# A change to a kernel

A Trainium2 kernel in raw Bass. Each change is traced through the code before it is run; then its result is given, and at the end why.

## The inputs

From the reference program:

~~~python
kernel_name = 'mk_dlrm_tower_d1_rec_r8_7ae8a9'
~~~

The reference program's inputs, by name, type and shape:

~~~text
dense_ctx: float32 [512, 16]
ids: int32 [512, 26]
tbl_0: float32 [1250, 32]
tbl_1: float32 [1000, 32]
tbl_2: float32 [1000, 32]
tbl_3: float32 [12500, 32]
tbl_4: float32 [12500, 32]
tbl_5: float32 [125000, 32]
tbl_6: float32 [12500, 32]
tbl_7: float32 [125000, 32]
tbl_8: float32 [1250, 32]
tbl_9: float32 [1000, 32]
tbl_10: float32 [1000, 32]
tbl_11: float32 [1000, 32]
tbl_12: float32 [125000, 32]
tbl_13: float32 [125000, 32]
tbl_14: float32 [12500, 32]
tbl_15: float32 [1250, 32]
tbl_16: float32 [1000, 32]
tbl_17: float32 [125000, 32]
tbl_18: float32 [1000, 32]
tbl_19: float32 [1000, 32]
tbl_20: float32 [1000, 32]
tbl_21: float32 [125000, 32]
tbl_22: float32 [12500, 32]
tbl_23: float32 [125000, 32]
tbl_24: float32 [12500, 32]
tbl_25: float32 [12500, 32]
W_top1: float32 [272, 512]
b_top1: float32 [512]
W_top2: float32 [512, 256]
b_top2: float32 [256]
W_top3: float32 [256, 1]
L0_rec_W1: float32 [128, 26, 26]
L0_rec_b1: float32 [128]
L0_rec_W2: float32 [128, 128, 26]
L0_rec_b2: float32 [128]
~~~

## The kernel

This version passes the check below. Parts that the changes do not touch are left out, as marked.

~~~python
import concourse.bass as bass
from concourse import mybir
from contextlib import ExitStack
P = 128
BATCH, FIELDS, EMB, HID = 512, 26, 32, 128
DENSE, TOP1, TOP2 = 16, 512, 256
TILES = BATCH // P
QUADS = P // EMB
STEPS = P // QUADS
def tri(m):
    return m * (m + 1) // 2
A, CUT = 14, 9
NB = FIELDS - A
AA0, BB0 = 1, 1 + tri(CUT)
ROWS0 = BB0 + tri(NB)
MID = tri(A) - tri(CUT)
ROWS1 = MID + A
PAIRS = ROWS0 + ROWS1
HALF = 64
SINGLES0, SINGLES1 = FIELDS + 1, FIELDS - CUT + 1
COLS = FIELDS + 2
SHORT = 5
LONG = SINGLES0 - SHORT
NEW = 6
SLOTS = SINGLES0 + NEW
UPPER = SHORT + NEW
Z1_ONE, Z1_MIX = 0, SLOTS
WSLOTS = SLOTS + 2
MIX = [(A, A + 8), (A + 8, FIELDS)]
MIX_ROWS = [8 * A, (NB - 8) * A + MID]
TOP = FIELDS - SHORT
BELOW = TOP - A
NM = A - CUT
MM, LM = ROWS0, ROWS0 + tri(NM)
XU = ROWS0 + MID
SQ = XU + NB * A
TRI = SQ + SHORT * BELOW
FW0, FW = SQ, TRI + tri(BELOW)
HIGH = BB0 + tri(SHORT)
KEPT = BB0
FIRST, STRIDE, LOOK, RUN = 1, 9, 2, 2
LOOKUPS = [FIRST + STRIDE * i + r for i in range(LOOK) for r in range(RUN)]
NL = len(LOOKUPS)
VOCAB, WAYS = 1000, 4
VP = VOCAB // (2 * WAYS)
GROUPS = [(0, 9), (9, 14), (21, 26), (16, 21), (14, 16)]
NG = len(GROUPS)
TURN = 4
TURNS = STEPS // TURN
def bb_row(z):
    return BB0 + tri(FIELDS - 1 - z)
def mm_row(m):
    return tri(NM) - tri(A - m)
def slot(f):
    return f + 1
def mid_cols(c0, c1):
    out = []
    if c0 < 15:
        out.append((c0, min(c1, 15), c0 + SLOTS - 15, 0))
    if c1 > 15:
        out.append((max(c0, 15), c1, max(c0, 15) + 7, HALF))
    return out
def program(nc, ids, tables, dense, W1, b1, W2, b2, Wt1, bt1, Wt2, bt2, Wt3, y):
    f32, i32, bf16 = mybir.dt.float32, mybir.dt.int32, mybir.dt.bfloat16
    ALU, ACT = mybir.AluOpType, mybir.ActivationFunctionType
    ctx = ExitStack()
    with ctx:
        def sb(name, shape, dt=f32):
            return ctx.enter_context(nc.sbuf_tensor(name, shape, dt))
        def ps(name):
            return ctx.enter_context(nc.psum_tensor(name, [P, 512], f32))
        def sem(name):
            return ctx.enter_context(nc.semaphore(name))
        idx = sb("idx", [P, TILES, FIELDS], i32)
        rows = sb("rows", [P, TILES, FIELDS * EMB])
        eT = sb("eT", [P, STEPS, FIELDS])
        FK = FW - KEPT
        region1 = sb("region1", [P, max(FIELDS * FK, STEPS * PAIRS)])
        F = region1[:, 0:FIELDS * FK].rearrange("p (j n) -> p j n", n=FK)
        pairs = [sb("pairs", [P, STEPS, PAIRS])[:, :, :],
                 region1[:, 0:STEPS * PAIRS].rearrange("p (s r) -> p s r", r=PAIRS)]
        e_diag = [sb(f"e_diag{n}", [P, STEPS, QUADS, COLS])[:, :, :, :] for n in (0, 1)]
        region2 = sb("region2", [P, WSLOTS * P])
        w2 = region2[:, 0:HID * FIELDS].rearrange("p (i j) -> p i j", j=FIELDS)
        WT = region2[:, :].rearrange("p (s h) -> p s h", h=P)
# ... lines 86 to 91 left out
        T = region3[:, :].rearrange("p (i s n) -> p i s n", i=2, n=P)
# ... lines 93 to 102 left out
        L = sb("L", [P, NB + 1, P])
        gmix = sb("gmix", [P, 2, P])
        w1 = sb("w1", [P, FIELDS, FIELDS])
        S = sb("S", [P, FW])
        region6 = sb("region6", [P, FIELDS * FIELDS])
        pair_sum = region6[:, :].rearrange("p (l m) -> p l m", m=FIELDS)
        yrow = region6[0:1, 0:BATCH].rearrange("o (q s t) -> o q s t", s=STEPS, t=TILES)
        ident = sb("ident", [P, P])
        wt1 = sb("wt1", [P, 2, TOP1])
        wt1d = sb("wt1d", [DENSE, TOP1])
        region5 = sb("region5", [P, TOP1 // P * TOP2])
        table = region5[:, 0:NL * 2 * WAYS * EMB].rearrange("p (i g c) -> p i g c", i=NL, g=2)
# ... lines 115 to 121 left out
        def ps_two(name):
            return ctx.enter_context(nc.psum_tensor(name, [P, 2, 512], f32))
        p_t1, p_zh = ps_two("p_t1"), ps_two("p_zh")
        p_t = [[ps("p_t00"), ps("p_t01")], [p_t1[:, 0, :], p_t1[:, 1, :]]]
        p_z2, p_h1, p_x, p_w = p_zh[:, 0, :], p_zh[:, 1, :], ps("p_x"), ps("p_w")
        p_w2 = [p_t[0][0], p_t[0][1], p_w, p_x]
        p_f = [p_t1, p_zh]
        p_wt = [p_t[0][0], p_w, p_x, p_t[1][0]]
        p_over, p_rows = p_t[1] + [p_z2, p_h1], [p_x, p_w, p_x, p_h1]
        ids_in, w1_in, w2_in, b1_in, small_in, dense_in, top_in = map(
            sem, ("ids_in", "w1_in", "w2_in", "b1_in", "small_in", "dense_in", "top_in"))
        field_in = [[sem(f"field_in{t}_{g}") for g in range(NG)] for t in range(TILES)]
        ident_zero, ident_ready = sem("ident_zero"), sem("ident_ready")
        diag_zero = [sem("diag_zero0"), sem("diag_zero1")]
        static_ready = [sem("static_ready0"), sem("static_ready1")]
        table_in, wsym_zero = sem("table_in"), sem("wsym_zero")
        count_made, count_ready, split, way_ready, over_ready, which_ready, ident_b_ready = map(
            sem, ("count_made", "count_ready", "split", "way_ready", "over_ready", "which_ready", "ident_b_ready"))
        over_done, hot_ready, look_done, chosen_ready, rows_ready = map(
            sem, ("over_done", "hot_ready", "look_done", "chosen_ready", "rows_ready"))
        dense_t, dense_saved = sem("dense_t"), sem("dense_saved")
        w2t_done, w2t_saved = sem("w2t_done"), sem("w2t_saved")
        s_sum, s_diag, s_ready, s_ready_dve = sem("s_sum"), sem("s_diag"), sem("s_ready"), sem("s_ready_dve")
        f_done, f_saved = sem("f_done"), sem("f_saved")
        high_two, mid_first, high_first, low_first, wsym_z1, wsym_ready = map(
            sem, ("high_two", "mid_first", "high_first", "low_first", "wsym_z1", "wsym_ready"))
        wt_done = sem("wt_done")
        wt_saved = [sem("wt_saved_act"), sem("wt_saved_dve")]
        et_ready, ep_ready, pairs_ready, diag_ready = map(sem, ("et_ready", "ep_ready", "pairs_ready", "diag_ready"))
        t_done = [sem("t0_done"), sem("t1_done")]
        t_saved = [sem("t0_saved"), sem("t1_saved")]
        mix_in = [sem(f"mix_in{t}") for t in range(TILES)]
        z1_done, z2_done, z_saved = map(sem, ("z1_done", "z2_done", "z_saved"))
# ... lines 155 to 159 left out
        WT_BANKS = -(-WSLOTS // 4)
        SMALL = 4
        MOVES = 3
        LAST = TILES - 1
        SLICES = [(25, 26), (23, 25), (21, 23), (19, 21), (17, 19), (15, 17), (14, 15), (13, 14), (11, 13),
                  (9, 11), (8, 9), (6, 8), (4, 6), (2, 4), (0, 2)]
        def f_count(j):
            return sum(1 for j0, j1 in SLICES if j1 > j)
        def h1_sum(c):
            return p_h1[:, c * P:(c + 1) * P] if c < 2 else p_z2[:, (c - 1) * P:c * P]
        def h2_sum(t, c):
            return p_w[:, 0:P] if t == LAST and c else p_x[:, (c + 1) * P:(c + 2) * P]
        def e_psum(t):
            bank = p_w if t else p_t[0][1]
            return bank[:, :].rearrange("p (b f) -> p b f", b=STEPS)
        PSUM_FIELDS = 512 // STEPS
        def gathered(g):
            return [f for f in range(*GROUPS[g]) if f not in LOOKUPS]
        def columns(k):
            return slice(k * TURN * QUADS, (k + 1) * TURN * QUADS)
        block = ctx.enter_context(nc.Block())
        @block.sync
        def _(sp):
            sp.dma_start(idx[:, :, :], ids.rearrange("(p t) f -> p t f", t=TILES)).then_inc(ids_in, 16)
            sp.dma_start(region2[:, 0:HID * FIELDS], W2.rearrange("h i j -> h (i j)")).then_inc(w2_in, 16)
            for i, f in enumerate(LOOKUPS):
                sp.dma_start(table[0:VP, i, :, :], tables[f].rearrange("(p g c) k -> p g (c k)", g=2, c=WAYS)
                              ).then_inc(table_in, 16)
            sp.dma_start(dense_rows[:, :, :], dense.rearrange("(p t) d -> p t d", t=TILES)).then_inc(dense_in, 16)
            sp.wait_ge(w2_in, 16)
            sp.wait_ge(table_in, 16 * NL)
            sp.dma_start(bias[:, 0:1], b1.unsqueeze(1), allow_slow_non_contiguous=True).then_inc(small_in, 16)
            sp.dma_start(bias[:, 1:2], b2.unsqueeze(1), allow_slow_non_contiguous=True).then_inc(small_in, 16)
            sp.dma_start(bias[:, 2:6], bt1.rearrange("(c p) -> p c", p=P),
                         allow_slow_non_contiguous=True).then_inc(small_in, 16)
            sp.dma_start(bias[:, 6:8], bt2.rearrange("(c p) -> p c", p=P),
                         allow_slow_non_contiguous=True).then_inc(small_in, 16)
            sp.dma_start(wt1[:, :, :], Wt1[0:2 * P, :].rearrange("(c p) n -> p c n", p=P)).then_inc(top_in, 16)
            sp.dma_start(wt1d[:, :], Wt1[2 * P:2 * P + DENSE, :]).then_inc(top_in, 16)
            sp.dma_start(wt3[:, :], Wt3.rearrange("(c p) o -> p (c o)", p=P),
                         allow_slow_non_contiguous=True).then_inc(top_in, 16)
            sp.wait_ge(look_done, TILES)
            sp.dma_start(wt2[:, :, :], Wt2.rearrange("(c p) n -> p c n", p=P)).then_inc(top_in, 16)
            for t in range(TILES):
                sp.wait_ge(t_saved[1], TURNS * (t + 1))
                if t:
                    sp.wait_ge(z1_done, t)
                for part, (c0, c1) in enumerate(MIX):
                    sp.dma_start(gmix[0:(c1 - c0) * A, part, :],
                                 L[MID:ROWS1, c0 - A:c1 - A, :]).then_inc(mix_in[t], 16)
                sp.dma_start(gmix[MIX_ROWS[1] - MID:MIX_ROWS[1], 1, :], L[0:MID, NB, :]).then_inc(mix_in[t], 16)
            sp.wait_ge(y_saved, TILES)
            sp.dma_start(y.rearrange("b o -> o b"), yrow[:, :, :, :].rearrange("o q s t -> o (q s t)")
                         ).then_inc(out_done, 16)
            sp.wait_ge(out_done, 16)
        @block.gpsimd
        def _(pool):
            nc.gpsimd.memset(ident[:, :], 0.0).then_inc(ident_zero, 1)
            pool.wait_ge(ident_zero, 1)
            nc.gpsimd.affine_select(out=ident[:, :], in_=ident[:, :], compare_op=ALU.not_equal, fill=1.0,
                                    base=0, pattern=[[-1, P]], channel_multiplier=1).then_inc(ident_ready, 1)
            nc.gpsimd.iota(count_i[:, 0:2], [[1, 2]], base=0, channel_multiplier=2).then_inc(count_made, 1)
            nc.gpsimd.iota(count_i[:, 2:2 + WAYS], [[1, WAYS]], base=0, channel_multiplier=0).then_inc(count_made, 1)
            pool.wait_ge(ids_in, 16)
            for t in range(TILES):
                for g in range(NG):
                    for f in gathered(g):
                        pool.indirect_dma_start(
                            rows[:, t, f * EMB:(f + 1) * EMB], None, tables[f],
                            bass.IndirectOffsetOnAxis(ap=idx[:, t, f:f + 1], axis=0),
                        ).then_inc(field_in[t][g], 16)
        @block.scalar
        def _(act):
            act.dma_start(w1[:, :, :], W1).then_inc(w1_in, 16)
            act.dma_start(S[:, 0:1], b1.unsqueeze(1), allow_slow_non_contiguous=True).then_inc(b1_in, 16)
            def spread(t, g):
                f0, f1 = GROUPS[g]
                act.wait_ge(et_ready, NG * t + g + 1)
                if g == 0:
                    if t < 2:
                        act.wait_ge(static_ready[t], 2)
                    else:
                        act.wait_ge(t_done[1], TURNS * (t - 1))
                if f0 < A:
                    nc.scalar.copy(pairs[t % 2][:, :, ROWS0 + MID + f0:ROWS0 + MID + f1], eT[:, :, f0:f1])
                for q in range(QUADS):
                    part = slice(q * EMB, (q + 1) * EMB)
                    last = nc.scalar.copy(e_diag[t % 2][part, :, q, slot(f0):slot(f1)], eT[part, :, f0:f1])
                last.then_inc(diag_ready, 1)
            def save_first(t, k):
                n, bank = TURNS * t + k, p_t[0][k % 2]
                cols = columns(k)
                act.wait_ge(t_done[0], n + 1)
                sums = bank[:, 0:TURN * SINGLES0 * QUADS].rearrange("p (b q s) -> p s b q", b=TURN, q=QUADS)
                nc.scalar.copy(T[0:ROWS0, t % 2, 0:LONG, cols].rearrange("p s (b q) -> p s b q", q=QUADS),
                               sums[0:ROWS0, 0:LONG, :, :])
                nc.scalar.copy(T[0:HALF, t % 2, LONG:SINGLES0, cols].rearrange("p s (b q) -> p s b q", q=QUADS),
                               sums[0:HALF, LONG:SINGLES0, :, :]).then_inc(t_saved[0], 1)
            def save_z(t):
                act.wait_ge(bias_ready, 1)
                if t:
                    act.wait_ge(h1_done, 2 * t)
                act.wait_ge(z2_done, t + 1)
                nc.scalar.activation(z[:, 1, :], p_z2[:, 0:P], ACT.Identity, bias=bias_k[:, 1:2]).then_inc(z_saved, 1)
                act.wait_ge(z1_done, t + 1)
                nc.scalar.activation(z[:, 0, :], p_x[:, 0:P], ACT.Identity, bias=bias_k[:, 0:1]).then_inc(z_saved, 1)
            def save_h1(t):
                if t:
                    act.wait_ge(h2_done, t)
                act.wait_ge(h1_done, 2 * t + 1)
                for c in range(TOP1 // P // (2 if t == LAST else 1)):
                    if c == 2:
                        act.wait_ge(h1_done, 2 * t + 2)
                    nc.scalar.activation(h1[:, c, :], h1_sum(c), ACT.Relu, bias=bias[:, 2 + c:3 + c]
                                         ).then_inc(h1_saved, 1)
            def save_h2(t):
                act.wait_ge(h2_done, t + 1)
                if t:
                    act.wait_ge(y_done, t)
                for c in range(TOP2 // P // (2 if t == LAST else 1)):
                    last = nc.scalar.activation(h2[:, c, :], h2_sum(t, c), ACT.Relu, bias=bias[:, 6 + c:7 + c])
                last.then_inc(h2_saved, 1)
            def save_y(t):
                act.wait_ge(y_done, t + 1)
                nc.scalar.copy(yrow[0:1, :, :, t], p_x[0:1, 0:P].rearrange("o (s q) -> o q s", q=QUADS)).then_inc(y_saved, 1)
# ... lines 285 to 298 left out
            for i, (j0, j1) in enumerate(W2T):
                n = j1 - j0
                act.wait_ge(w2t_done, i + 1)
                nc.scalar.copy(w2T[:, j0:j1, :],
                               p_w2[i % 4][:, 0:n * P].rearrange("p (j h) -> p j h", h=P)).then_inc(w2t_saved, 1)
            def save_dense():
                act.wait_ge(dense_t, 1)
                nc.scalar.copy(denseT[0:DENSE, :, :, :],
                               p_t[0][0][0:DENSE, :].rearrange("d (t q s) -> d t s q", t=TILES, q=QUADS)
                               ).then_inc(dense_saved, 1)
            def save_f(n):
                j0, j1 = SLICES[n]
                banks = p_f[n % 2][:, 0:j1 - j0, :]
                act.wait_ge(f_done, n + 1)
                own = BB0 if j0 < A else ROWS0 if j0 < TOP else HIGH
                for j in reversed(range(j0, j1)):
# ... lines 315 to 322 left out
                c0, c1 = (KEPT if j0 < A else XU), (FW if j0 >= TOP else FW0)
                nc.scalar.copy(F[:, j0:j1, c0 - KEPT:c1 - KEPT][:, ::-1, :], banks[:, :, c0:c1]).then_inc(f_saved, 1)
            for n in range(len(SLICES)):
                save_f(n)
                if n == 0:
                    save_dense()
                if n == 1:
                    act.wait_ge(s_ready_dve, 1)
                    nc.scalar.copy(wsym[:, Z1_ONE, 1:ROWS0], S[:, 1:ROWS0]).then_inc(wsym_z1, 1)
                if n == 2:
                    spread(0, 0)
                if n == 4:
                    spread(0, 1)
                if n == 9:
                    spread(0, 2)
                if n == 13:
                    spread(0, 3)
            spread(0, 4)
            def save_second(t, k, engine_copy):
                bank = p_t[1][k % 2]
                cols = columns(k)
                sums = bank[:, 0:TURN * SINGLES1 * QUADS].rearrange("p (b q s) -> p s b q", b=TURN, q=QUADS)
                engine_copy(L[0:ROWS1, :, cols].rearrange("p s (b q) -> p s b q", q=QUADS),
                            sums[0:ROWS1, A - CUT:SINGLES1, :, :])
                engine_copy(T[0:HALF, t % 2, SINGLES0:SLOTS, cols].rearrange("p s (b q) -> p s b q", q=QUADS),
                            sums[0:HALF, 0:NEW, :, :])
                return engine_copy(T[HALF:P, t % 2, LONG:SLOTS, cols].rearrange("p s (b q) -> p s b q", q=QUADS),
                                   sums[0:HALF, NEW:NEW + UPPER, :, :])
            for k in range(TURNS):
                save_first(0, k)
                act.wait_ge(t_done[1], k + 1)
                save_second(0, k, nc.scalar.copy).then_inc(t_saved[1], 1)
            for i in range(0, WT_BANKS, 2):
                n = min(4, WSLOTS - 4 * i)
                act.wait_ge(wt_done, i + 1)
                nc.scalar.copy(WT[0:ROWS0, 4 * i:4 * i + n, :],
                               p_wt[i % 4][0:ROWS0, 0:n * P].rearrange("p (s h) -> p s h", h=P)).then_inc(wt_saved[0], 1)
            for t in range(1, TILES):
                for g in range(NG - 2):
# ... lines 362 to 374 left out
            save_y(LAST)
        @block.vector
        def _(dve):
            def diag_zeros(n):
                nc.vector.memset(e_diag[n][:, :, :, :], 0.0).then_inc(diag_zero[n], 1)
            def diag_ones(n):
                dve.wait_ge(diag_zero[n], 1)
                for q in range(QUADS):
                    last = nc.vector.memset(e_diag[n][q * EMB:(q + 1) * EMB, :, q, 0:COLS:COLS - 1], 1.0)
                last.then_inc(static_ready[n], 1)
            def pairs_static(n):
                nc.vector.memset(pairs[n][:, :, 0:1], 1.0).then_inc(static_ready[n], 1)
            diag_zeros(0)
            diag_ones(0)
            pairs_static(0)
            nc.vector.memset(wsym[:, Z1_ONE, 0:1], 0.0)
            nc.vector.memset(wsym[:, slot(TOP):SINGLES0, HIGH:HALF], 0.0)
            nc.vector.memset(wsym[:, Z1_MIX:WSLOTS, min(MIX_ROWS):ROWS0], 0.0)
            nc.vector.memset(wsym[:, SINGLES0:SLOTS, MID:HALF], 0.0).then_inc(wsym_zero, 1)
            dve.wait_ge(ident_ready, 1)
            nc.vector.tensor_copy(ident_b[:, :], ident[:, :]).then_inc(ident_b_ready, 1)
            dve.wait_ge(count_made, 2)
            nc.vector.tensor_copy(count[:, :], count_i[:, :]).then_inc(count_ready, 1)
            def split_rows():
                dve.wait_ge(ids_in, 16)
                for i in range(LOOK):
                    ids_of = idx[:, :, FIRST + STRIDE * i:FIRST + STRIDE * i + RUN]
                    nc.vector.tensor_scalar(over_i[:, :, RUN * i:RUN * (i + 1)], ids_of, WAYS.bit_length() - 1, None,
                                            ALU.logical_shift_right).then_inc(split, 1)
                    nc.vector.tensor_scalar(way_i[:, :, RUN * i:RUN * (i + 1)], ids_of, WAYS - 1, None,
                                            ALU.bitwise_and).then_inc(split, 1)
                dve.wait_ge(split, 2 * LOOK)
                nc.vector.tensor_copy(over[:, :, :], over_i[:, :, :]).then_inc(over_ready, 1)
                nc.vector.tensor_copy(way[:, :, :], way_i[:, :, :]).then_inc(way_ready, 1)
                dve.wait_ge(way_ready, 1)
                dve.wait_ge(count_ready, 1)
                nc.vector.tensor_tensor(
                    which[:, :, :, :].rearrange("p t i c -> p (t i) c"),
                    way[:, :, :].rearrange("p t i -> p (t i)").unsqueeze(2).to_broadcast([P, TILES * NL, WAYS]),
                    count[:, 2:2 + WAYS].unsqueeze(1).to_broadcast([P, TILES * NL, WAYS]),
                    ALU.is_equal).then_inc(which_ready, 1)
            def one_hot(t):
                dve.wait_ge(over_done, t + 1)
                for g in (0, 1):
                    nc.vector.tensor_scalar(hot[0:VP, t, g, :], p_over[t][0:VP, 0:NL * P],
                                            count[0:VP, g:g + 1], None, ALU.is_equal).then_inc(hot_ready, 1)
            def choose(t):
                dve.wait_ge(look_done, t + 1)
                if t:
                    dve.wait_ge(rows_ready, t)
                nc.vector.tensor_tensor(
                    chosen[:, :, :, :].rearrange("p i c k -> p (i c) k"),
                    p_rows[t][:, 0:NL * WAYS * EMB].rearrange("p (ic k) -> p ic k", k=EMB),
                    which[:, t, :, :].rearrange("p i c -> p (i c)").unsqueeze(2).to_broadcast([P, NL * WAYS, EMB]),
                    ALU.mult).then_inc(chosen_ready, 1)
                dve.wait_ge(chosen_ready, t + 1)
                for i in range(LOOK):
                    f = FIRST + STRIDE * i
                    last = nc.vector.tensor_reduce(
                        rows[:, t, f * EMB:(f + RUN) * EMB].rearrange("p (f k) -> p f k", k=EMB),
                        chosen[:, RUN * i:RUN * (i + 1), :, :].rearrange("p i c k -> p i k c"),
                        mybir.AxisListType.X, ALU.add)
                last.then_inc(rows_ready, 1)
            def first_sums():
                dve.wait_ge(w1_in, 16)
                nc.vector.tensor_tensor(pair_sum[:, :, :], w1[:, :, :], w1[:, :, :].rearrange("p l m -> p m l"), ALU.add
                                        ).then_inc(s_sum, 1)
                dve.wait_ge(s_sum, 1)
                nc.vector.tensor_copy(pair_sum[:, :, :].rearrange("p l m -> p (l m)")[:, ::FIELDS + 1],
                                      w1[:, :, :].rearrange("p l m -> p (l m)")[:, ::FIELDS + 1]).then_inc(s_diag, 1)
            def first_weights():
                dve.wait_ge(s_diag, 1)
                for u in range(A, FIELDS):
                    nc.vector.tensor_copy(S[:, bb_row(u):bb_row(u) + FIELDS - u], pair_sum[:, u, u:FIELDS])
                nc.vector.tensor_copy(S[:, SQ:TRI].rearrange("p (x u) -> p x u", u=BELOW), pair_sum[:, TOP:FIELDS, A:TOP])
                for y in range(A, TOP):
                    last = nc.vector.tensor_copy(S[:, TRI + tri(y - A):TRI + tri(y - A) + y - A + 1],
                                                 pair_sum[:, y, A:y + 1])
                last.then_inc(s_ready_dve, 1)
            split_rows()
            first_sums()
            for t in range(TILES):
                one_hot(t)
            first_weights()
            dve.wait_ge(which_ready, 1)
            def rows_to_columns(t, g):
                f0, f1 = GROUPS[g]
                dve.wait_ge(field_in[t][g], 16 * len(gathered(g)))
                dve.wait_ge(rows_ready, t + 1)
                if t and g == 0:
                    dve.wait_ge(diag_ready, NG * t)
                nc.vector.transpose(eT[:, :, f0:f1].rearrange("p b f -> p f b"),
                                    rows[:, t, f0 * EMB:f1 * EMB].rearrange("p (f k) -> p f k", k=EMB)
                                    ).then_inc(et_ready, 1)
            def columns_in_psum(t, g):
                f0, f1 = GROUPS[g][0], min(GROUPS[g][1], CUT + PSUM_FIELDS)
                nc.vector.transpose(e_psum(t)[:, :, f0 - CUT:f1 - CUT].rearrange("p b f -> p f b"),
                                    rows[:, t, f0 * EMB:f1 * EMB].rearrange("p (f k) -> p f k", k=EMB)
                                    ).then_inc(ep_ready, 1)
            def products(t, g):
                f0, f1 = GROUPS[g]
                dve.wait_ge(et_ready, NG * t + g + 1)
                if g:
                    dve.wait_ge(ep_ready, (NG - 1) * t + g)
                if t >= 2 and g == 0:
                    dve.wait_ge(t_done[1], TURNS * (t - 1))
                for m in range(f0, f1) if f0 < A else reversed(range(f0, f1)):
                    if m < CUT:
                        parts = [(AA0 + tri(m), 0, m + 1)]
                    elif m < A:
                        parts = [(MM + mm_row(m), m, A), (LM + (m - CUT) * CUT, 0, CUT)]
                    else:
                        parts = [(bb_row(m), m, FIELDS)]
                    own = e_psum(t)[:, :, m - CUT:m - CUT + 1] if 0 <= m - CUT < PSUM_FIELDS else eT[:, :, m:m + 1]
                    for r, a0, a1 in parts:
                        last = nc.vector.tensor_tensor(
                            pairs[t % 2][:, :, r:r + a1 - a0], eT[:, :, a0:a1],
                            own.to_broadcast([P, STEPS, a1 - a0]), ALU.mult)
                last.then_inc(pairs_ready, 1)
            def group(t, g):
                rows_to_columns(t, g)
                columns_in_psum(t, g)
                products(t, g)
            def f_of(j0, j1, c0, c1):
                return F[:, j0:j1, c0 - KEPT:c1 - KEPT]
            def x_of(j0, j1):
                return f_of(j0, j1, XU, SQ).rearrange("p j (u a) -> p j u a", a=A)
            def add(dst, src):
                return nc.vector.tensor_tensor(dst, dst, src, ALU.add)
            def high_pairs(m):
                dve.wait_ge(f_saved, f_count(m))
                return nc.vector.tensor_tensor(
                    wsym[:, slot(0):slot(A), bb_row(m) + 1:bb_row(m) + FIELDS - m],
                    x_of(m, m + 1)[:, 0, m + 1 - A:NB, :].rearrange("p y a -> p a y"),
                    x_of(m + 1, FIELDS)[:, :, m - A, :].rearrange("p y a -> p a y"), ALU.add).then_inc(high_two, 1)
            def top_fields():
                dve.wait_ge(f_saved, f_count(A))
                square = f_of(TOP, FIELDS, SQ, TRI).rearrange("p j (x z) -> p j x z", z=BELOW)
                for j in range(TOP, FIELDS):
                    last = add(wsym[:, slot(A):slot(TOP), bb_row(j):bb_row(j) + FIELDS - j],
                               square[:, j - TOP, j - TOP:SHORT, :].rearrange("p x z -> p z x"))
                for y in range(A, TOP):
                    r = bb_row(y) - y
                    c = TRI + tri(y - A)
                    last = add(wsym[:, slot(A):slot(y + 1), r + TOP:r + FIELDS],
                               f_of(TOP, FIELDS, c, c + y - A + 1).rearrange("p j z -> p z j"))
                last.then_inc(high_first, 1)
            def top_pairs():
                dve.wait_ge(high_first, 1)
                square = f_of(TOP, FIELDS, SQ, TRI).rearrange("p j (x z) -> p j x z", z=BELOW)
                for y in range(TOP, FIELDS - 1):
                    add(wsym[:, slot(A):slot(TOP), bb_row(y) + 1:bb_row(y) + FIELDS - y],
                        square[:, y + 1 - TOP:SHORT, y - TOP, :].rearrange("p j z -> p z j"))
            def high_slots(c0, c1, row, n):
                return [(slice(u0 - A, u1 - A), wsym[:, s:s + u1 - u0, half + row:half + row + n])
                        for u0, u1, s, half in mid_cols(c0, c1)]
            def middle_low(fields):
                for us, dst in high_slots(A, FIELDS, LM - MM, NM * CUT):
                    if fields == "middle":
                        src = x_of(CUT, A)[:, :, us, 0:CUT].rearrange("p m u l -> p u m l")
                    else:
                        src = x_of(0, CUT)[:, :, us, CUT:A].rearrange("p l u m -> p u m l")
                    last = add(dst.rearrange("p u (m l) -> p u m l", l=CUT), src)
                return last
            def middle_first():
                dve.wait_ge(f_saved, f_count(CUT))
                for m in range(CUT, A):
                    for us, dst in high_slots(A, FIELDS, mm_row(m), A - m):
                        add(dst, x_of(m, m + 1)[:, 0, us, m:A])
                middle_low("middle").then_inc(mid_first, 1)
            def middle_second():
                dve.wait_ge(mid_first, 1)
                for m in range(CUT, A - 1):
                    for us, dst in high_slots(A, FIELDS, mm_row(m) + 1, A - 1 - m):
                        add(dst, x_of(m + 1, A)[:, :, us, m].rearrange("p m u -> p u m"))
            def low_pairs_first(b0, b1):
                dve.wait_ge(f_saved, f_count(b0))
                for b in reversed(range(b0, b1)):
                    rows_b = slice(AA0 + tri(b), AA0 + tri(b) + b + 1)
                    add(wsym[:, slot(A):slot(FIELDS), rows_b], x_of(b, b + 1)[:, 0, :, 0:b + 1])
                    last = add(wsym[:, slot(CUT):slot(A), rows_b],
                               f_of(b, b + 1, LM, XU)[:, 0, :].rearrange("p (m l) -> p m l", l=CUT)[:, :, 0:b + 1])
                return last
            def low_pairs_second():
                for b in range(1, CUT):
                    rows_b = slice(AA0 + tri(b), AA0 + tri(b) + b)
                    add(wsym[:, slot(A):slot(FIELDS), rows_b], x_of(0, b)[:, :, :, b].rearrange("p a u -> p u a"))
                    add(wsym[:, slot(CUT):slot(A), rows_b],
                        f_of(0, b, LM, XU).rearrange("p a (m l) -> p m a l", l=CUT)[:, :, :, b])
            def low_of_middle_pairs():
                for m in range(CUT, A):
                    (_, _, s, half), = mid_cols(m, m + 1)
                    r = half + LM - MM + (m - CUT) * CUT
                    add(wsym[:, s, r:half + MID].rearrange("p (m l) -> p m l", l=CUT),
                        f_of(0, CUT, MM + mm_row(m), MM + mm_row(m) + A - m).rearrange("p l m -> p m l"))
            def own_high_rows(a0, a1):
                dve.wait_ge(f_saved, f_count(a0))
                add(wsym[:, slot(a0):slot(a1), BB0:ROWS0], f_of(a0, a1, BB0, ROWS0))
# ... lines 573 to 581 left out
            group(0, 2)
            for m in reversed(range(A, 20)):
                high_pairs(m)
            diag_zeros(1)
            group(0, 3)
            group(0, 4)
            choose(1)
            top_fields()
            top_pairs()
            middle_first()
            dve.wait_ge(high_two, NB - 1)
            own_high_rows(CUT, A)
            middle_second()
            low_pairs_first(4, CUT)
            low_pairs_first(0, 4).then_inc(low_first, 1)
            dve.wait_ge(low_first, 1)
            low_pairs_second()
            own_high_rows(0, CUT)
            low_of_middle_pairs()
            middle_low("low").then_inc(wsym_ready, 1)
            dve.wait_ge(wsym_ready, 1)
            pairs_static(1)
            diag_ones(1)
            choose(2)
            choose(3)
            dve.wait_ge(small_in, 16 * SMALL)
            nc.vector.tensor_scalar(bias_k[:, :], bias[:, 0:2], float(EMB), None, ALU.mult).then_inc(bias_ready, 1)
            def save_second(t, k):
                bank = p_t[1][k % 2]
                cols = columns(k)
                dve.wait_ge(t_done[1], TURNS * t + k + 1)
                sums = bank[:, 0:TURN * SINGLES1 * QUADS].rearrange("p (b q s) -> p s b q", b=TURN, q=QUADS)
                nc.vector.tensor_copy(L[0:ROWS1, :, cols].rearrange("p s (b q) -> p s b q", q=QUADS),
                                      sums[0:ROWS1, A - CUT:SINGLES1, :, :])
                nc.vector.tensor_copy(T[0:HALF, t % 2, SINGLES0:SLOTS, cols].rearrange("p s (b q) -> p s b q", q=QUADS),
                                      sums[0:HALF, 0:NEW, :, :])
                nc.vector.tensor_copy(T[HALF:P, t % 2, LONG:SLOTS, cols].rearrange("p s (b q) -> p s b q", q=QUADS),
                                      sums[0:HALF, NEW:NEW + UPPER, :, :]).then_inc(t_saved[1], 1)
            for t in range(1, TILES):
                rows_to_columns(t, 0)
                rows_to_columns(t, 1)
                if t == 1:
                    for i in range(1, WT_BANKS, 2):
                        dve.wait_ge(wt_done, i + 1)
                        nc.vector.tensor_copy(WT[0:ROWS0, 4 * i:4 * i + 4, :],
                                              p_wt[i % 4][0:ROWS0, :].rearrange("p (s h) -> p s h", h=P)
                                              ).then_inc(wt_saved[1], 1)
                rows_to_columns(t, 2)
                if t == 1:
                    dve.wait_ge(wt_saved[1], WT_BANKS // 2)
                columns_in_psum(t, 1)
                columns_in_psum(t, 2)
# ... lines 634 to 646 left out
            dve.wait_ge(y_done, LAST)
            nc.vector.tensor_scalar(h2[:, 1, :], h2_sum(LAST, 1), bias[:, 7:8], 0.0, ALU.add, ALU.max).then_inc(h2_saved_dve, 1)
        @block.tensor
        def _(pe):
            def spread_over(t):
                for i in range(NL):
                    last = nc.tensor.matmul(p_over[t][0:VP, i * P:(i + 1) * P],
                                            over[:, t, i:i + 1].to_broadcast([P, VP]), ident_b[:, :],
                                            start=True, stop=True)
                last.then_inc(over_done, 1)
            def look_up(t):
                pe.wait_ge(hot_ready, 2 * (t + 1))
                for i in range(NL):
                    for g in (0, 1):
                        last = nc.tensor.matmul(p_rows[t][:, i * P:(i + 1) * P], hot[0:VP, t, g, i * P:(i + 1) * P],
                                                table[0:VP, i, g, :], start=(g == 0), stop=(g == 1))
                last.then_inc(look_done, 1)
            pe.wait_ge(ident_ready, 1)
            pe.wait_ge(ident_b_ready, 1)
            pe.wait_ge(over_ready, 1)
# ... lines 667 to 682 left out
            for n, (j0, j1) in enumerate(SLICES):
# ... lines 684 to 698 left out
                if n == 4:
                    pe.wait_ge(w2t_saved, len(W2T))
                    look_up(1)
            pe.wait_ge(chosen_ready, 1)
            look_up(2)
            pe.wait_ge(f_saved, len(SLICES) - 1)
            look_up(3)
            def turn(t, k):
                n = TURNS * t + k
                if n >= 2:
                    pe.wait_ge(t_saved[0], n - 1)
                for b in range(TURN):
                    s, w = k * TURN + b, SINGLES0 * QUADS
                    last = nc.tensor.matmul(
                        p_t[0][k % 2][0:ROWS0, b * w:(b + 1) * w].rearrange("p (q j) -> p q j", q=QUADS), pairs[t % 2][:, s, 0:ROWS0],
                        e_diag[t % 2][:, s, :, 0:SINGLES0], start=True, stop=True)
                last.then_inc(t_done[0], 1)
                if n >= 2:
                    pe.wait_ge(t_saved[1], n - 1)
                for b in range(TURN):
                    s, w = k * TURN + b, SINGLES1 * QUADS
                    last = nc.tensor.matmul(
                        p_t[1][k % 2][0:ROWS1, b * w:(b + 1) * w].rearrange("p (q j) -> p q j", q=QUADS), pairs[t % 2][:, s, ROWS0:PAIRS],
                        e_diag[t % 2][:, s, :, slot(CUT):COLS], start=True, stop=True)
                last.then_inc(t_done[1], 1)
            def first_turn(t):
                pe.wait_ge(pairs_ready, NG * (t + 1))
                pe.wait_ge(diag_ready, NG * (t + 1))
                turn(t, 0)
            def weighted(out, terms, cleared=False):
                for n, (w, x) in enumerate(terms):
                    last = nc.tensor.matmul(out, w, x, start=(n == 0 and not cleared), stop=(n == len(terms) - 1),
                                            skip_group_check=cleared)
                return last
            def dense_part(t):
                if t:
                    pe.wait_ge(h1_saved, 4 * t)
                for c in range(TOP1 // P):
                    nc.tensor.matmul(h1_sum(c), wt1d[:, c * P:(c + 1) * P],
                                     denseT[:, t, :, :].rearrange("d s q -> d (s q)"),
                                     start=(c % 2 == 0), stop=False, skip_group_check=True)
            def z_sums(t):
                for chunk in (0, 1):
                    pe.wait_ge(t_saved[chunk], TURNS * (t + 1))
                if t:
                    pe.wait_ge(y_saved, t)
                    pe.wait_ge(z_saved, 2 * t)
                weighted(p_z2[:, 0:P], [(WT[0:ROWS0, s, :], T[0:ROWS0, t % 2, s, :]) for s in range(SLOTS) if s != Z1_ONE],
                         cleared=True).then_inc(z2_done, 1)
                pe.wait_ge(mix_in[t], 16 * MOVES)
                weighted(p_x[:, 0:P], [(WT[0:ROWS0, Z1_ONE, :], T[0:ROWS0, t % 2, Z1_ONE, :])]
                         + [(WT[0:MIX_ROWS[m], Z1_MIX + m, :], gmix[0:MIX_ROWS[m], m, :]) for m in (0, 1)]
                         ).then_inc(z1_done, 1)
            def h1_sums(t):
                for n, half in enumerate((1, 0)):
                    pe.wait_ge(z_saved, 2 * t + n + 1)
                    for c in range(TOP1 // P):
                        last = nc.tensor.matmul(h1_sum(c), wt1[:, half, c * P:(c + 1) * P], z[:, half, :],
                                                start=False, stop=(n == 1), skip_group_check=True)
                        if n == 1 and c % 2 == 1:
                            last.then_inc(h1_done, 1)
            def h2_sums(t):
                for k in range(TOP1 // P):
                    if t == LAST and k >= 2:
                        pe.wait_ge(h1_saved_dve, k - 1)
                    else:
                        pe.wait_ge(h1_saved, 4 * t + k + 1)
                    for c in range(TOP2 // P):
                        last = nc.tensor.matmul(h2_sum(t, c), wt2[:, k, c * P:(c + 1) * P], h1[:, k, :],
                                                start=(k == 0 and (c == 0 or t == LAST)), stop=(k == TOP1 // P - 1),
                                                skip_group_check=True)
                last.then_inc(h2_done, 1)
            def y_sums(t):
                for k in range(TOP2 // P):
                    if t == LAST and k:
                        pe.wait_ge(h2_saved_dve, 1)
                    else:
                        pe.wait_ge(h2_saved, t + 1)
                    last = nc.tensor.matmul(p_x[0:1, 0:P], wt3[:, k:k + 1], h2[:, k, :],
                                            start=(k == 0), stop=(k == TOP2 // P - 1))
                last.then_inc(y_done, 1)
            pe.wait_ge(f_saved, len(SLICES))
            pe.wait_ge(dense_saved, 1)
            first_turn(0)
            for k in range(1, TURNS):
                turn(0, k)
            pe.wait_ge(rows_ready, 3)
            pe.wait_ge(t_saved[0], TURNS - 1)
            pe.wait_ge(t_saved[1], TURNS - 1)
            pe.wait_ge(wsym_ready, 1)
            pe.wait_ge(wsym_z1, 2)
            for i in range(WT_BANKS):
                if i >= 4:
                    pe.wait_ge(wt_saved[i % 2], i // 2 - 1)
                for s in range(4 * i, min(4 * i + 4, WSLOTS)):
                    last = nc.tensor.transpose(p_wt[i % 4][0:ROWS0, (s % 4) * P:(s % 4 + 1) * P],
                                               wsym[:, s, 0:ROWS0], ident[:, :])
                last.then_inc(wt_done, 1)
            pe.wait_ge(rows_ready, TILES)
            pe.wait_ge(top_in, 16 * 4)
            dense_part(0)
            pe.wait_ge(wt_saved[0], -(-WT_BANKS // 2))
            pe.wait_ge(wt_saved[1], WT_BANKS // 2)
            for t in range(TILES):
                z_sums(t)
                h1_sums(t)
# ... lines 805 to 812 left out
def kernel(**inputs):
# ... lines 814 to 818 left out
    def dram(name):
        a = np.ascontiguousarray(inputs[name])
        arrays[f"in_{name}"] = a
        return nc.dram_tensor(f"in_{name}", a.shape, mybir.dt.from_np(a.dtype), kind="ExternalInput").ap()
    y = nc.dram_tensor("out_y", (BATCH, 1), mybir.dt.float32, kind="ExternalOutput").ap()
# ... lines 824 to 829 left out
~~~

## The check

Each version is built for the chip and then run in the instruction-level simulator with its race detector on. The run must end, and the outputs must be finite and agree with the reference within bounds. A version can fail by a data race, a semaphore race, a deadlock, NaN or inf, wrong values, a read of memory that it has not written, or a refusal by the build. The simulator fills memory that was never written with NaN and refuses most reads of bytes that still belong to an earlier tile. The race detector takes semaphore waits and drains, with what follows from them, as order. Queue order serves between TensorE's matmuls and transposes, except in the row-tile case below; on another engine it does not order a compute instruction's write after an earlier compute instruction's read, whatever the distance. It also counts as data races, when nothing orders them, two engines on one PSUM bank and 32-partition quadrant, reads included; two matmuls from different row tiles of one tiling mode into one bank and quadrant; and two Pool instructions in which different Q7 cores both read or both write the same 16 partitions, the cores being counted from each operand's start partition. A wait on an engine's compute instruction covers its earlier compute instructions. Most reads of SBUF or PSUM bytes last written under another tensor's name are refused, padding included.

## Change 1, to the kernel above

~~~diff
--- before.py
+++ after.py
@@ -108,6 +108,7 @@
         pair_sum = region6[:, :].rearrange("p (l m) -> p l m", m=FIELDS)
         yrow = region6[0:1, 0:BATCH].rearrange("o (q s t) -> o q s t", s=STEPS, t=TILES)
         ident = sb("ident", [P, P])
+        zero = sb("zero", [P, 1])
         wt1 = sb("wt1", [P, 2, TOP1])
         wt1d = sb("wt1d", [DENSE, TOP1])
         region5 = sb("region5", [P, TOP1 // P * TOP2])
@@ -126,12 +127,12 @@
         p_z2, p_h1, p_x, p_w = p_zh[:, 0, :], p_zh[:, 1, :], ps("p_x"), ps("p_w")
         p_w2 = [p_t[0][0], p_t[0][1], p_w, p_x]
         p_f = [p_t1, p_zh]
-        p_wt = [p_t[0][0], p_w, p_x, p_t[1][0]]
-        p_over, p_rows = p_t[1] + [p_z2, p_h1], [p_x, p_w, p_x, p_h1]
+        p_wt = [p_t[0][0], p_w, p_t[1][0], p_t[0][1]]
+        p_over, p_rows = p_t[1] + [p_z2, p_h1], [p_x, p_w, p_z2, p_x]
         ids_in, w1_in, w2_in, b1_in, small_in, dense_in, top_in = map(
             sem, ("ids_in", "w1_in", "w2_in", "b1_in", "small_in", "dense_in", "top_in"))
         field_in = [[sem(f"field_in{t}_{g}") for g in range(NG)] for t in range(TILES)]
-        ident_zero, ident_ready = sem("ident_zero"), sem("ident_ready")
+        zero_made, ident_zero, ident_ready = sem("zero_made"), sem("ident_zero"), sem("ident_ready")
         diag_zero = [sem("diag_zero0"), sem("diag_zero1")]
         static_ready = [sem("static_ready0"), sem("static_ready1")]
         table_in, wsym_zero = sem("table_in"), sem("wsym_zero")
@@ -214,6 +215,7 @@
             sp.wait_ge(out_done, 16)
         @block.gpsimd
         def _(pool):
+            nc.gpsimd.memset(zero[:, :], 0.0).then_inc(zero_made, 1)
             nc.gpsimd.memset(ident[:, :], 0.0).then_inc(ident_zero, 1)
             pool.wait_ge(ident_zero, 1)
             nc.gpsimd.affine_select(out=ident[:, :], in_=ident[:, :], compare_op=ALU.not_equal, fill=1.0,
@@ -232,12 +234,16 @@
         def _(act):
             act.dma_start(w1[:, :, :], W1).then_inc(w1_in, 16)
             act.dma_start(S[:, 0:1], b1.unsqueeze(1), allow_slow_non_contiguous=True).then_inc(b1_in, 16)
+            act.wait_ge(zero_made, 1)
+            for n in (0, 1):
+                nc.scalar.copy(e_diag[n].rearrange("p s q c -> p (s q c)"),
+                               zero[:, :].to_broadcast([P, STEPS * QUADS * COLS])).then_inc(diag_zero[n], 1)
             def spread(t, g):
                 f0, f1 = GROUPS[g]
                 act.wait_ge(et_ready, NG * t + g + 1)
                 if g == 0:
                     if t < 2:
-                        act.wait_ge(static_ready[t], 2)
+                        act.wait_ge(static_ready[t], 1 + QUADS)
                     else:
                         act.wait_ge(t_done[1], TURNS * (t - 1))
                 if f0 < A:
@@ -335,9 +341,6 @@
                     spread(0, 1)
                 if n == 9:
                     spread(0, 2)
-                if n == 13:
-                    spread(0, 3)
-            spread(0, 4)
             def save_second(t, k, engine_copy):
                 bank = p_t[1][k % 2]
                 cols = columns(k)
@@ -375,18 +378,13 @@
             save_y(LAST)
         @block.vector
         def _(dve):
-            def diag_zeros(n):
-                nc.vector.memset(e_diag[n][:, :, :, :], 0.0).then_inc(diag_zero[n], 1)
-            def diag_ones(n):
+            def diag_ones(n, q):
                 dve.wait_ge(diag_zero[n], 1)
-                for q in range(QUADS):
-                    last = nc.vector.memset(e_diag[n][q * EMB:(q + 1) * EMB, :, q, 0:COLS:COLS - 1], 1.0)
-                last.then_inc(static_ready[n], 1)
+                nc.vector.memset(e_diag[n][q * EMB:(q + 1) * EMB, :, q, 0:COLS:COLS - 1], 1.0).then_inc(static_ready[n], 1)
             def pairs_static(n):
                 nc.vector.memset(pairs[n][:, :, 0:1], 1.0).then_inc(static_ready[n], 1)
-            diag_zeros(0)
-            diag_ones(0)
             pairs_static(0)
+            pairs_static(1)
             nc.vector.memset(wsym[:, Z1_ONE, 0:1], 0.0)
             nc.vector.memset(wsym[:, slot(TOP):SINGLES0, HIGH:HALF], 0.0)
             nc.vector.memset(wsym[:, Z1_MIX:WSLOTS, min(MIX_ROWS):ROWS0], 0.0)
@@ -435,11 +433,12 @@
                         chosen[:, RUN * i:RUN * (i + 1), :, :].rearrange("p i c k -> p i k c"),
                         mybir.AxisListType.X, ALU.add)
                 last.then_inc(rows_ready, 1)
-            def first_sums():
+            def first_sums(l0, l1):
                 dve.wait_ge(w1_in, 16)
-                nc.vector.tensor_tensor(pair_sum[:, :, :], w1[:, :, :], w1[:, :, :].rearrange("p l m -> p m l"), ALU.add
-                                        ).then_inc(s_sum, 1)
-                dve.wait_ge(s_sum, 1)
+                nc.vector.tensor_tensor(pair_sum[:, l0:l1, :], w1[:, l0:l1, :],
+                                        w1[:, :, l0:l1].rearrange("p l m -> p m l"), ALU.add).then_inc(s_sum, 1)
+            def first_diagonal():
+                dve.wait_ge(s_sum, 2)
                 nc.vector.tensor_copy(pair_sum[:, :, :].rearrange("p l m -> p (l m)")[:, ::FIELDS + 1],
                                       w1[:, :, :].rearrange("p l m -> p (l m)")[:, ::FIELDS + 1]).then_inc(s_diag, 1)
             def first_weights():
@@ -452,9 +451,15 @@
                                                  pair_sum[:, y, A:y + 1])
                 last.then_inc(s_ready_dve, 1)
             split_rows()
-            first_sums()
-            for t in range(TILES):
-                one_hot(t)
+            for q in range(QUADS):
+                diag_ones(0, q)
+            one_hot(0)
+            first_sums(0, FIELDS // 2)
+            one_hot(1)
+            first_sums(FIELDS // 2, FIELDS)
+            first_diagonal()
+            one_hot(2)
+            one_hot(3)
             first_weights()
             dve.wait_ge(which_ready, 1)
             def rows_to_columns(t, g):
@@ -495,6 +500,12 @@
                 rows_to_columns(t, g)
                 columns_in_psum(t, g)
                 products(t, g)
+            def spread(t, g):
+                f0, f1 = GROUPS[g]
+                for q in range(QUADS):
+                    part = slice(q * EMB, (q + 1) * EMB)
+                    last = nc.vector.tensor_copy(e_diag[t % 2][part, :, q, slot(f0):slot(f1)], eT[part, :, f0:f1])
+                last.then_inc(diag_ready, 1)
             def f_of(j0, j1, c0, c1):
                 return F[:, j0:j1, c0 - KEPT:c1 - KEPT]
             def x_of(j0, j1):
@@ -555,8 +566,8 @@
                     last = add(wsym[:, slot(CUT):slot(A), rows_b],
                                f_of(b, b + 1, LM, XU)[:, 0, :].rearrange("p (m l) -> p m l", l=CUT)[:, :, 0:b + 1])
                 return last
-            def low_pairs_second():
-                for b in range(1, CUT):
+            def low_pairs_second(b0, b1):
+                for b in range(b0, b1):
                     rows_b = slice(AA0 + tri(b), AA0 + tri(b) + b)
                     add(wsym[:, slot(A):slot(FIELDS), rows_b], x_of(0, b)[:, :, :, b].rearrange("p a u -> p u a"))
                     add(wsym[:, slot(CUT):slot(A), rows_b],
@@ -582,28 +593,32 @@
             group(0, 2)
             for m in reversed(range(A, 20)):
                 high_pairs(m)
-            diag_zeros(1)
             group(0, 3)
+            spread(0, 3)
             group(0, 4)
-            choose(1)
+            spread(0, 4)
             top_fields()
+            diag_ones(1, 0)
             top_pairs()
             middle_first()
+            choose(1)
             dve.wait_ge(high_two, NB - 1)
             own_high_rows(CUT, A)
             middle_second()
+            diag_ones(1, 1)
             low_pairs_first(4, CUT)
             low_pairs_first(0, 4).then_inc(low_first, 1)
+            rows_to_columns(1, 0)
             dve.wait_ge(low_first, 1)
-            low_pairs_second()
+            low_pairs_second(1, 6)
+            diag_ones(1, 2)
+            low_pairs_second(6, CUT)
+            diag_ones(1, 3)
             own_high_rows(0, CUT)
+            rows_to_columns(1, 1)
             low_of_middle_pairs()
             middle_low("low").then_inc(wsym_ready, 1)
-            dve.wait_ge(wsym_ready, 1)
-            pairs_static(1)
-            diag_ones(1)
             choose(2)
-            choose(3)
             dve.wait_ge(small_in, 16 * SMALL)
             nc.vector.tensor_scalar(bias_k[:, :], bias[:, 0:2], float(EMB), None, ALU.mult).then_inc(bias_ready, 1)
             def save_second(t, k):
@@ -617,15 +632,15 @@
                                       sums[0:HALF, 0:NEW, :, :])
                 nc.vector.tensor_copy(T[HALF:P, t % 2, LONG:SLOTS, cols].rearrange("p s (b q) -> p s b q", q=QUADS),
                                       sums[0:HALF, NEW:NEW + UPPER, :, :]).then_inc(t_saved[1], 1)
+            for i in range(1, WT_BANKS, 2):
+                dve.wait_ge(wt_done, i + 1)
+                nc.vector.tensor_copy(WT[0:ROWS0, 4 * i:4 * i + 4, :],
+                                      p_wt[i % 4][0:ROWS0, :].rearrange("p (s h) -> p s h", h=P)).then_inc(wt_saved[1], 1)
+            choose(3)
             for t in range(1, TILES):
-                rows_to_columns(t, 0)
-                rows_to_columns(t, 1)
-                if t == 1:
-                    for i in range(1, WT_BANKS, 2):
-                        dve.wait_ge(wt_done, i + 1)
-                        nc.vector.tensor_copy(WT[0:ROWS0, 4 * i:4 * i + 4, :],
-                                              p_wt[i % 4][0:ROWS0, :].rearrange("p (s h) -> p s h", h=P)
-                                              ).then_inc(wt_saved[1], 1)
+                if t > 1:
+                    rows_to_columns(t, 0)
+                    rows_to_columns(t, 1)
                 rows_to_columns(t, 2)
                 if t == 1:
                     dve.wait_ge(wt_saved[1], WT_BANKS // 2)
@@ -725,10 +740,9 @@
                 pe.wait_ge(pairs_ready, NG * (t + 1))
                 pe.wait_ge(diag_ready, NG * (t + 1))
                 turn(t, 0)
-            def weighted(out, terms, cleared=False):
+            def weighted(out, terms):
                 for n, (w, x) in enumerate(terms):
-                    last = nc.tensor.matmul(out, w, x, start=(n == 0 and not cleared), stop=(n == len(terms) - 1),
-                                            skip_group_check=cleared)
+                    last = nc.tensor.matmul(out, w, x, start=(n == 0), stop=(n == len(terms) - 1))
                 return last
             def dense_part(t):
                 if t:
@@ -743,8 +757,15 @@
                 if t:
                     pe.wait_ge(y_saved, t)
                     pe.wait_ge(z_saved, 2 * t)
-                weighted(p_z2[:, 0:P], [(WT[0:ROWS0, s, :], T[0:ROWS0, t % 2, s, :]) for s in range(SLOTS) if s != Z1_ONE],
-                         cleared=True).then_inc(z2_done, 1)
+                for s in range(SLOTS):
+                    if t == 0 and s % 4 == 0:
+                        pe.wait_ge(wt_saved[s // 4 % 2], s // 8 + 1)
+                    if s != Z1_ONE:
+                        last = nc.tensor.matmul(p_z2[:, 0:P], WT[0:ROWS0, s, :], T[0:ROWS0, t % 2, s, :],
+                                                start=False, stop=(s == SLOTS - 1), skip_group_check=True)
+                last.then_inc(z2_done, 1)
+                if t == 0:
+                    pe.wait_ge(rows_ready, TILES)
                 pe.wait_ge(mix_in[t], 16 * MOVES)
                 weighted(p_x[:, 0:P], [(WT[0:ROWS0, Z1_ONE, :], T[0:ROWS0, t % 2, Z1_ONE, :])]
                          + [(WT[0:MIX_ROWS[m], Z1_MIX + m, :], gmix[0:MIX_ROWS[m], m, :]) for m in (0, 1)]
@@ -782,23 +803,23 @@
             first_turn(0)
             for k in range(1, TURNS):
                 turn(0, k)
-            pe.wait_ge(rows_ready, 3)
+            pe.wait_ge(rows_ready, 2)
             pe.wait_ge(t_saved[0], TURNS - 1)
             pe.wait_ge(t_saved[1], TURNS - 1)
             pe.wait_ge(wsym_ready, 1)
             pe.wait_ge(wsym_z1, 2)
             for i in range(WT_BANKS):
+                if i == 3:
+                    pe.wait_ge(t_saved[0], TURNS)
                 if i >= 4:
                     pe.wait_ge(wt_saved[i % 2], i // 2 - 1)
                 for s in range(4 * i, min(4 * i + 4, WSLOTS)):
                     last = nc.tensor.transpose(p_wt[i % 4][0:ROWS0, (s % 4) * P:(s % 4 + 1) * P],
                                                wsym[:, s, 0:ROWS0], ident[:, :])
                 last.then_inc(wt_done, 1)
-            pe.wait_ge(rows_ready, TILES)
+            pe.wait_ge(rows_ready, 3)
             pe.wait_ge(top_in, 16 * 4)
             dense_part(0)
-            pe.wait_ge(wt_saved[0], -(-WT_BANKS // 2))
-            pe.wait_ge(wt_saved[1], WT_BANKS // 2)
             for t in range(TILES):
                 z_sums(t)
                 h1_sums(t)
~~~

### Trace

1. The hunks, in order.
- New SBUF tensor `zero` [P, 1] and semaphore `zero_made`; Pool memsets `zero`.
- `p_wt` becomes [p_t00, p_w, p_t1 bank 0, p_t01]; `p_rows` becomes [p_x, p_w, p_z2, p_x].
- ScalarE zeroes both `e_diag` by a broadcast copy of `zero`, incrementing `diag_zero[n]`; its `static_ready` wait becomes 1 + QUADS = 5.
- ScalarE drops `spread(0, 3)` and `spread(0, 4)`.
- `diag_zeros` goes; `diag_ones(n, q)` increments once per quadrant; `pairs_static(1)` moves to the top of the VectorE program.
- `first_sums` is split in two, `first_diagonal` waits `s_sum` ≥ 2.
- New VectorE `spread`, incrementing `diag_ready`.
- `low_pairs_second` is split; `choose(1)`, `choose(3)`, `rows_to_columns(1, 0/1)` and the WT copies move; `dve.wait_ge(wsym_ready, 1)` goes.
- TensorE: the `p_z2` sum waits on `wt_saved` per bank; the `rows_ready` waits change; a new `t_saved[0]` wait at i == 3.

2. `zero` and `e_diag`. Pool writes `zero`, ScalarE waits `zero_made` ≥ 1, and `diag_ones` waits `diag_zero[n]` ≥ 1. The copy is SBUF to SBUF with 32·4·28 = 3584 elements per partition, inside ScalarE's free-dim limit. `static_ready[n]` receives 1 from `pairs_static` and 4 from `diag_ones`, total 5, matching the wait. `zero` itself holds 4 bytes per partition.

3. `pair_sum`. Rows 0:13 and 13:26 are written by two adds, each incrementing `s_sum`; `first_diagonal` waits for 2 before writing the diagonal over them. Shapes are [P, 13, 26] on all three operands, so the split is sound.

4. Does `pairs[1]` share bytes with anything live at the top of the program? `F = region1[:, 0:FIELDS * FK]` and `pairs[1] = region1[:, 0:STEPS * PAIRS]` are views of the same tensor.
Numbers: BB0 = 46, ROWS0 = 124, MID = 105 − 45 = 60, ROWS1 = 74, PAIRS = 198. XU = 184, SQ = 352, BELOW = 7, TRI = 387, FW = 415, FK = 369.
`pairs_static(1)` writes 1.0 at offsets s·198, s = 0..31. `save_f` writes `F[:, j0:j1, c0 - KEPT:c1 - KEPT]`:
- s = 0: offset 0 is F row 0, column 0. For j0 < A, c0 = KEPT and c1 = FW0 = 352, so columns 0..305 are written by the slice (0, 2).
- s = 1: offset 198 is row 0, column 198, written.
- s = 2: offset 396 is row 1, column 27, written.
- s = 31: offset 6138 is row 16, column 234; there c0 = XU gives columns 138..305, written.
- s = 11: offset 2178 is row 5, column 333, beyond 305, not written.
So most of these offsets are written by both engines.

5. Which write comes last? In the passing code the memset followed `dve.wait_ge(wsym_ready, 1)`, after every VectorE read of F, each behind `f_saved`. Now it is the second VectorE instruction. ScalarE's `save_f(14)`, the slice (0, 2), follows `spread(0, 0)` at n == 2, which waits `static_ready[0]` ≥ 5. Four of those increments come from `diag_ones(0, q)`, issued after `pairs_static(1)`, and a wait on an engine's compute instruction covers its earlier compute instructions. Slices n = 0..2 hold rows 21..25, offsets from 7749, above 6138. The memset is therefore ordered before every F write that overlaps it, and this pair is no race.

6. What reads the column later? `turn` reads `pairs[t % 2][:, s, 0:ROWS0]` for t = 1 and 3. `products` writes from AA0 = 1 upward and ScalarE's `spread` writes from ROWS0 + MID, so no printed line rewrites column 0. It holds F values in place of 1.0. They are finite and written under `region1`, so tiles 1 and 3 get wrong sums on every schedule, provided the run reaches the end.

7. The removed `wsym_ready` wait also ordered later writes of `pairs[1]` after the F reads. `products(1, 0)` waits on `et_ready` ≥ 6, whose increment comes from `rows_to_columns(1, 0)`, now issued before `low_pairs_second`. That no longer covers the last F reads. But `dve.wait_ge(wt_done, i + 1)` follows TensorE's `pe.wait_ge(wsym_ready, 1)`, which closes it for VectorE. ScalarE's `spread(1, ·)` comes after its own `wt_done` waits, and is closed likewise.

8. VectorE `spread(0, 3)` reads `eT[:, :, 16:21]`. `products(0, 3)` before it waits `et_ready` ≥ 4, covering the transpose; for g = 4 the wait is ≥ 5. Its writes to `e_diag[0]` slots 17..21 and 15..16 follow the zeroing through `diag_zero[0]`; the ones sit in columns 0 and 27.

9. `diag_ready` now has two incrementing engines: ScalarE 3, VectorE 2 for tile 0. Can the wait ≥ 5 (`rows_to_columns(1, 0)`, `first_turn(0)`) be met by other increments? The sixth comes from ScalarE `spread(1, 0)`, which waits `et_ready` ≥ 6, given only after VectorE passed its wait ≥ 5; it also follows `save_first`, after TensorE passed its wait. Both waits see exactly these five. The same wait orders the `eT` overwrite after all tile 0 reads.

10. `p_rows`. `look_up(2)` writes `p_z2`, earlier read by `one_hot(2)` and used as `p_f[1]` bank 0. `hot_ready` ≥ 6 covers the first. The waits of the slice loop are left out. Odd slices use `p_zh`; the last is n = 13, (2, 4). The printed wait before `look_up(2)` is only `chosen_ready` ≥ 1, from `choose(0)`; `f_saved` ≥ 14 is waited after it. If the unseen lines wait only for slice n − 2, then slice 14 gives `f_saved` ≥ 13, and ScalarE's read of `p_z2` in `save_f(13)` is unordered with `look_up(2)`. `one_hot(2)` ran long before, so `hot_ready` gives no cover. In the passing code the `p_zh` lookup was `look_up(3)` into `p_h1`, placed directly after `pe.wait_ge(f_saved, len(SLICES) - 1)`, which equals 14: exactly the save of slice 13. No hunk moves that wait. TensorE writes slice 13 into both banks of `p_zh`, then `look_up(2)` overwrites bank 0 with `start=(g == 0)`, and no printed line orders ScalarE's copy `banks[:, :, c0:c1]` before it.

11. Could `choose(0)` close it? It must precede `rows_to_columns(0, 0)` (`rows_ready` ≥ 1), which feeds `spread(0, 0)` at n == 2 on ScalarE, so it precedes `save_f(13)` and covers nothing of it. A wait on `f_saved` ≥ 14 inside slice 14 is the only remaining cover and is not printed. The Trainium skill, PSUM — Partial Sum Buffer, states that a TensorE write and a ScalarE read of one bank and quadrant collide.

12. Remaining places. `look_up(3)` into `p_x` follows `chosen_ready` ≥ 1, the read of `p_x` by `choose(0)`. `p_wt[3]` = p_t01 waits `t_saved[0]` ≥ 8, its last save (k = 7). `p_wt[1]` = `p_w` follows `rows_ready` ≥ 2. `dense_part(0)` follows `rows_ready` ≥ 3 for `p_z2`; `p_x` is rewritten after `rows_ready` ≥ 4. WSLOTS = 35, 9 banks: s = 32 waits `wt_saved[0]` ≥ 5, covering slots 32..34. No wait cycle appears: `choose(3)` follows `wt_done`, which needs only `rows_ready` ≥ 2.

13. Weighing. Step 6 gives wrong values, seen only when outputs are compared at the end. Steps 10 and 11 give an unordered TensorE write against a ScalarE read of `p_z2`, met early in the run, before any turn. The forecast is a data race on `p_z2` between `save_f(13)` and `look_up(2)`, with wrong values second if an unprinted wait covers it.

Verdict before the run: it fails with a data race (chance of passing: 3 in 100).

### Result

The version failed with a data race.

~~~text
PsumBankConflict: PSUM bank conflict (core 0): Activation READ(p_zh) and the earlier PE WRITE(p_zh) both use PSUM bank 2, partitions 0-31, and nothing orders them: the earlier instruction is PE instruction #96 and engine Activation is only synchronized with PE instructions through #86.
Prior Instruction I-1517 :  PE Matmult out=[dt.float32@p_zh_set+384:[[1024, 128], [1, 128]]] in=[dt.float32@region5_set+896:[[1024, 125], [1, 128]], dt.float32@region3_set+7168:[[8448, 125], [1, 128]]] start_tensor_calc=False stop_tensor_calc=True tile_size=(128, 128) tile_position=(0, 0)  update:S[look_done]++1
Current Instruction I-494 : ACT TensorCopy wait:S[f_done]>=14 out=[dt.float32@region4_set+512:[[4480, 128], [-128, 2], [1, 46]]] in=[dt.float32@p_zh_set:[[1024, 128], [512, 2], [1, 46]]] 
~~~

## Trying a fix

Step 10 found it: `look_up(2)` (`look_done`, `region5`) writes `p_zh` bank 0; Activation's read, `f_done` ≥ 14, is in `save_f(13)`. The `f_saved` ≥ 14 wait must precede that lookup. Step 6's overwritten ones also need `pairs_static(1)` after the F reads; the `wt_done` waits supply that order.

~~~diff
--- before.py
+++ after.py
@@ -385,5 +385,4 @@
                 nc.vector.memset(pairs[n][:, :, 0:1], 1.0).then_inc(static_ready[n], 1)
             pairs_static(0)
-            pairs_static(1)
             nc.vector.memset(wsym[:, Z1_ONE, 0:1], 0.0)
             nc.vector.memset(wsym[:, slot(TOP):SINGLES0, HIGH:HALF], 0.0)
@@ -637,4 +636,5 @@
                 nc.vector.tensor_copy(WT[0:ROWS0, 4 * i:4 * i + 4, :],
                                       p_wt[i % 4][0:ROWS0, :].rearrange("p (s h) -> p s h", h=P)).then_inc(wt_saved[1], 1)
+            pairs_static(1)
             choose(3)
             for t in range(1, TILES):
@@ -716,6 +716,6 @@
                     look_up(1)
             pe.wait_ge(chosen_ready, 1)
+            pe.wait_ge(f_saved, len(SLICES) - 1)
             look_up(2)
-            pe.wait_ge(f_saved, len(SLICES) - 1)
             look_up(3)
             def turn(t, k):
~~~

The moved wait covers slice 13's reads before `p_z2` is overwritten. The ones now follow `wt_done`, which TensorE gives only after `wsym_ready`, so every F access is past. `static_ready[1]` still totals 5, and ScalarE's WT copies precede its wait on it, so no cycle appears. The remaining risk is a hidden alias: `z2_done` can now precede `choose(3)`, and the layout of `chosen` and `z` is left out. Passing is likely. Chance of passing: 82 in 100.

The patched version passed the check.

The pass confirms that the two moves together suffice; neither was tested alone, and the patched version was not run on a chip. The first cures the race: 14 is exactly the count that the save of slice 13 supplies. `look_up(2)` gives up its overlap with the saves it now waits for, and `pairs_static(1)` its early place. Mending `p_rows` instead, with `p_x` for `look_up(2)` and `p_z2` as its last entry, would leave `look_up(2)` early, but `dense_part(0)`, which writes `p_z2` after `rows_ready` ≥ 3, would then need `rows_ready` ≥ 4, since `choose(3)` would read that bank. The try's claim that ScalarE's WT copies precede its wait on `static_ready[1]` rests on the left-out call of `spread(1, 0)`. The forecast's hidden alias of `chosen` and `z` did not show.

## Why change 1 failed

The rule comes from the message and from the Trainium skill, PSUM — Partial Sum Buffer: two engines on one bank and quadrant need an order, whichever columns they touch.

In the original kernel the lookup into `p_zh` was `look_up(3)`, placed after `pe.wait_ge(f_saved, len(SLICES) - 1)`. The lookup before that wait wrote `p_x`, which no slice sum uses.

A chip would likely be harmed (not run): a collision error, or slice sums overwritten before they are saved.

The column of ones was protected by `dve.wait_ge(wsym_ready, 1)`, which put its memset after the F reads. Bytes shared by two views keep only the last write.

The trace in hindsight. Steps 10 and 11 decided it. Step 10 rested on the left-out waits of the slice loop, and step 11 left open a wait on `f_saved` ≥ 14 inside slice 14. The message settles that no such wait orders the pair. Step 10 quotes the copy `banks[:, :, c0:c1]`, which starts at KEPT = 46; the reported read starts at column 0 and takes 46 columns, so it is likely a left-out copy of the same `save_f(13)`. Step 7's claim about ScalarE's `spread(1, ·)` and step 11's placing of `choose(0)` also rested on left-out lines. Step 6's wrong values were not run; the patched version moves that memset as well, so its pass does not test them.

To carry over. When a list of PSUM banks is reordered in raw Bass, find for each entry the bank's previous reads and writes by other engines and the wait that orders the new TensorE write after them, and check the bank's next user in the same way. A wait written for one position in the list does not move with the bank.
